# A change to a kernel

A Trainium2 kernel in raw Bass. Each change is traced through the code before it is run; then its result is given, and at the end why.

## The inputs

The reference program's inputs, by name, type and shape:

~~~text
x: float32 [10000, 1024]
src: int32 [12500]
dst: int32 [12500]
L0_gnn_W: float32 [1024, 1024]
L0_gnn_b: float32 [1024]
L0_ffn_ln_g: float32 [1024]
L0_ffn_ln_b: float32 [1024]
L0_ffn_w1: float32 [64, 1024]
L0_ffn_w2: float32 [1024, 64]
~~~

## The kernel

This version passes the check below. Parts that the changes do not touch are left out, as marked.

~~~python
from contextlib import ExitStack
import concourse.bass as bass
from concourse import mybir
from concourse.alu_op_type import AluOpType as ALU
F32, F16, BF16, I32 = mybir.dt.float32, mybir.dt.float16, mybir.dt.bfloat16, mybir.dt.int32
ACT = mybir.ActivationFunctionType
AX = mybir.AxisListType.X
RMAX = bass.bass_isa.ReduceOp.max
P = 128
N, D, H, E = 10000, 1024, 64, 12500
DC = D // P
TILES = -(-N // P)
LAST = TILES - 1
TAIL = N - LAST * P
PAIRS = -(-TILES // 2)
# ... lines 16 to 18 left out
EPS_LN = 1e-5
EPS_Q = 1e-5
QMAX = 127.0
MAGIC = 1.5 * 2.0 ** 23
ZS = 0.125
SAMPLE = 9
RANK1 = N * D - 10188799
RANK2 = N * H - 636799
# ... lines 27 to 32 left out
        self.slot, self.odd = c % 4, c % 2
        self.po = (c // 2) % 2
        self.last = isinstance(i, int) and 4 * i + c == LAST
# ... lines 36 to 39 left out
    def turn(self):
        return self.i + self.c // 4
# ... lines 42 to 44 left out
    def plus(self, n):
        return Tile(self.i, self.c + n)
    def within(self, lo, hi):
        return not isinstance(self.i, int) or lo <= self.t < hi
def after(eng, sem, n):
    if not isinstance(n, int) or n > 0:
        eng.wait_ge(sem, n)
# ... lines 52 to 54 left out
        eng.nop(nofuse=True)
class Steps:
    def __init__(self, eng, sem):
        self.eng, self.sem, self.base, self.n, self.outer = eng, sem, 0, 0, []
    def link(self, ins, alone=False):
        self.n += 1
        ins.then_inc(self.sem, 1)
        if alone:
            wait_alone(self.eng, self.sem, self.base + self.n)
        else:
            self.eng.wait_ge(self.sem, self.base + self.n)
    def enter(self, i, first, per):
        self.outer.append((self.base, self.n, per))
        self.base, self.n = self.base + self.n - first * per + per * i, 0
    def leave(self, turns):
        base, n, per = self.outer.pop()
        assert self.n == per, (self.n, per)
        self.base, self.n = base, n + turns * per
def build(nc, x_in, src_in, dst_in, w_in, b_in, lng_in, lnb_in, w1_in, w2_in, out):
    top = ExitStack()
    def dram(name, shape, dt=F32):
        return nc.dram_tensor(name, shape, dt, kind="Internal").ap()
    x1_dram, h2_dram = dram("x1_rows", (N, D)), dram("h2_rows", (N, D))
    dis_dram = dram("dis_table", (NPAD, 1))
    own_dram = dram("own_table", (NPAD, 1))
    def sb(ctx, name, shape, dt=F32):
        return ctx.enter_context(nc.sbuf_tensor(name, shape, dt))
    def ps(ctx, name, shape, dt=F32):
        return ctx.enter_context(nc.psum_tensor(name, shape, dt))
    def sem(ctx, name):
        return ctx.enter_context(nc.semaphore(name))
    iota = sb(top, "iota", [P, GROUP])
    ones = sb(top, "ones", [P, P])
# ... lines 88 to 91 left out
    edge_row = sb(top, "edge_row", [P, PAIRS], I32)
    edge_key = sb(top, "edge_key", [P, PAIRS])
# ... lines 94 to 100 stand in the diff
    amax = sb(top, "amax", [P, 2])
    wsc = sb(top, "wsc", [P, 1])
    kap = sb(top, "kap", [P, 8])
# ... lines 104 to 109 left out
    cand = sb(lay, "cand", [P, TILES * 8])
    over = sb(lay, "over", [P, TILES])
# ... lines 112 to 143 left out
        junk = sb(c, "junk_prep", [P, D], BF16)
# ... lines 145 to 150 left out
        s_const = sem(c, "constants_ready")
        s_hot, s_deg = sem(c, "degree_hots_ready"), sem(c, "degrees_counted")
        s_std, s_inv = sem(c, "degree_roots_ready"), sem(c, "degree_tables_ready")
        s_tot, s_off = sem(c, "group_counts_ready"), sem(c, "group_offsets_ready")
# ... lines 155 to 161 left out
        s_dve = sem(c, "prepare_dve_steps")
# ... lines 163 to 366 left out
    class Search:
# ... lines 368 to 376 left out
        def start(self, st):
            v = nc.vector
# ... lines 379 to 391 stand in the diff
                                              in1=self.bit[:, 0:1], op0=ALU.is_lt, op1=ALU.mult)
            st.link(last)
            for j in range(self.w):
                last = v.scalar_tensor_tensor(out=self.trial[:, j:j + 1], in0=self.trial[:, j:j + 1],
# ... lines 396 to 404 stand in the diff
    with ExitStack() as c:
        xs = sb(c, "xs", [P, 4, D])
# ... lines 407 to 419 left out
        sam = sb(c, "sam", [P, SAMPLE * 16])
        mask = sb(c, "mask", [P, D])
        top8 = sb(c, "top8", [P, 4, 8])
        junk = sb(c, "junk_layers", [P, D], BF16)
# ... lines 424 to 439 left out
        find = Search(c, "sample", 2)
        def steps_over(eng, body, first, lo, hi, last, st=None, per=0, between=None):
# ... lines 442 to 455 left out
        with nc.Block() as block:
            @block.sync
            def _(sp):
                def load(t):
                    after(sp, S["x1_ready"], t.t - 3)
                    rows = TAIL if t.last else P
                    if t.last:
                        src = x_in[LAST * P:N, :]
                    else:
                        src = x_in[bass.ds(t.t * P, P), :]
                    sp.dma_start(xs[0:rows, t.slot, :], src).then_inc(loaded[t.slot], 16)
                def place(t):
                    return (TAIL, slice(LAST * P, N)) if t.last else (P, bass.ds(t.t * P, P))
                def step(t):
                    rows, dst = place(t)
                    after(sp, S["x1_ready"], t.t + 1)
                    sp.dma_start(x1_dram[dst, :], x1[0:rows, t.odd, :]).then_inc(x1_out[t.odd], 16)
                    nxt = t.plus(4)
                    if nxt.within(0, TILES):
                        load(nxt)
                    if t.plus(-1).within(0, TILES):
                        store_h2(t.plus(-1))
# ... lines 478 to 623 left out
                def step(k):
                    t = k.plus(1)
                    if t.within(0, TILES):
                        turn_over(t)
                    if k.within(0, TILES):
                        multiply(k)
# ... lines 630 to 644 left out
            def _(dve):
# ... lines 646 to 663 left out
                def step(k):
# ... lines 665 to 703 left out
                    if t.within(0, TILES):
                        dve.wait_ge(S["abs_ready"], t.t + 1)
                        if isinstance(t.i, int) and t.t < SAMPLE:
                            v.max(sam[:, t.t * 16:t.t * 16 + 8], vsam[:, t.t, 0:512])
                            v.max(sam[:, t.t * 16 + 8:t.t * 16 + 16], vsam[:, t.t, 512:1024]).then_inc(S["kept"], 1)
                        else:
                            keep(t, vs[:, t.odd, :]).then_inc(S["kept"], 1)
                def bracket():
                    dve.wait_ge(S["kept"], SAMPLE)
                    find.start(st)
                    st.link(v.memset(find.k[:, 0:1], SLO))
# ... lines 715 to 721 stand in the diff
                        st.link(keep(Tile(0, k), vsam[:, k, :]))
                per = (2 * 4 + 2) + 4 + 2 * 4 + 2 * 2 + 2 * 4
                steps_over(dve, step, -3, LO, HI, LAST + 3, st=st, per=per, between=bracket)
    CT, CR = N // 125, 125
    with ExitStack() as c:
# ... lines 727 to 745 left out
        py = ps(c, "c_py", [P, DC, P])
        pp = ps(c, "c_pp", [CR, D])
        s_in, s_s, s_t, s_st, s_eye = (sem(c, "c_" + n) for n in ("edges_in", "s_in", "t_in", "stored", "eye_ready"))
        s_var, s_root, s_z, s_hot, s_a, s_as, s_y, s_ya, s_yt, s_yb, s_pp, s_res = (sem(c, "c_" + n) for n in (
            "stats_ready", "root_ready", "z_ready", "hots_ready", "counts_ready", "counts_copied", "part_ready",
            "part_added", "own_turned", "y_ready", "multiplied", "rows_ready"))
        s_dve = sem(c, "c_dve_steps")
        with nc.Block() as block:
# ... lines 754 to 756 left out
            def _(sp):
                with crowded(sp):
# ... lines 759 to 773 stand in the diff
            @block.gpsimd
            def _(pool):
                with crowded(pool):
                    nc.gpsimd.memset(eye[:, :], 0.0).then_inc(s_eye, 1)
                    pool.wait_ge(s_eye, 1)
                    nc.gpsimd.affine_select(out=eye[:, :], in_=eye[:, :], compare_op=ALU.not_equal, fill=1.0, base=0,
                                            pattern=[[-1, P]], channel_multiplier=1).then_inc(s_eye, 1)
            @block.scalar
            def _(act):
                with crowded(act):
                    with act.Fori(0, CT) as t:
                        with act.Fori(0, CT + 1) as s:
                            act.wait_ge(s_var, t * (CT + 2) + s + 1)
                            nc.scalar.activation(std[:, :], mv[:, 1:2], ACT.Sqrt, bias=eps_x[0:CR, 0:1]).then_inc(s_root, 1)
                        act.wait_ge(s_var, t * (CT + 2) + CT + 2)
                        nc.scalar.activation(std[:, :], mv[:, 1:2], ACT.Sqrt, bias=eps_xx[0:CR, 0:1],
                                             scale=1.0 + EPS_LN).then_inc(s_root, 1)
            @block.tensor
            def _(pe):
                with crowded(pe):
                    pe.wait_ge(s_eye, 2)
                    with pe.Fori(0, CT) as t:
                        with pe.Fori(0, CT) as s:
                            pe.wait_ge(s_hot, t * CT + s + 1)
# ... lines 798 to 801 left out
                            pe.wait_ge(s_as, t * CT + s + 1)
                            for d in range(DC):
# ... lines 804 to 810 stand in the diff
                        last.then_inc(s_yt, 1)
                        pe.wait_ge(s_yb, t + 1)
# ... lines 813 to 821 left out
            def _(dve):
# ... lines 823 to 838 left out
                def hot(n):
                    st.link(v.tensor_scalar(rel[:, n, :], ef[:, n, :], off[0:EP, n:n + 1], None, ALU.subtract))
# ... lines 841 to 846 stand in the diff
                    st.link(v.scalar_tensor_tensor(out=ef[:, 0, :], in0=own[:, :], scalar=-2.0 * N, in1=ef[:, 0, :],
                                                   op0=ALU.mult, op1=ALU.add))
                    st.link(v.memset(off[:, 0:1], 0.0))
                    with dve.Fori(0, CT) as t:
# ... lines 851 to 854 left out
                        with dve.Fori(0, CT) as s:
                            st.enter(s, 0, 8)
# ... lines 857 to 863 stand in the diff
                            dve.wait_ge(s_y, t * CT + s + 1)
                            st.link(v.tensor_tensor(yacc[:, :, :], py[:, :, 0:CR], yacc[:, :, :], ALU.add))
# ... lines 866 to 869 left out
                        normalise(xr[:, 0, :], wt[:, 0:1], z[:, :], t * (CT + 2) + CT + 1).then_inc(s_z, 1)
# ... lines 871 to 882 left out
                        v.tensor_tensor(res[:, 1, :], res[:, 1, :], lnb[0:CR, :], ALU.add).then_inc(s_res, 1)
                    st.leave(CT)
    with ExitStack() as c:
        part = sb(c, "part", [P, 4])
        tot = sb(c, "tot", [P, 4])
        chk = sb(c, "chk", [P, 6])
        junk = sb(c, "junk_range", [P, TILES * 8])
        find = Search(c, "range1", 1)
        psum = ps(c, "range1_sums", [P, 8])
        s_part, s_tot = sem(c, "range1_parts_ready"), sem(c, "range1_totals_ready")
        s_dve = sem(c, "range1_dve_steps")
        with nc.Block() as block:
            @block.tensor
# ... lines 896 to 903 stand in the diff
                st = Steps(dve, s_dve)
                v.tensor_reduce(part[:, 0:1], over[:, :], AX, ALU.add).then_inc(s_part, 1)
                dve.wait_ge(s_part, 1)
                v.tensor_scalar(junk[:, :], cand[:, :], brk[:, 1:2], None, ALU.is_equal, ALU.add,
                                accum_out=part[:, 1:2]).then_inc(s_part, 1)
                dve.wait_ge(s_part, 2)
                v.tensor_scalar(junk[:, :], cand[:, :], brk[:, 0:1], None, ALU.is_ge, ALU.add,
                                accum_out=part[:, 2:3]).then_inc(s_part, 1)
                dve.wait_ge(s_part, 3)
                v.tensor_scalar(junk[:, 0:TILES], cand[:, :].rearrange("p (t k) -> p t k", k=8)[:, :, 7], brk[:, 0:1], None,
                                ALU.is_ge, ALU.add, accum_out=part[:, 3:4]).then_inc(s_part, 1)
                dve.wait_ge(s_tot, 1)
# ... lines 916 to 920 left out
                st.link(v.tensor_tensor(chk[:, 2:3], tot[:, 2:3], find.k[:, :], ALU.is_lt))
                st.link(v.tensor_scalar(chk[:, 3:4], tot[:, 3:4], 0.0, None, ALU.is_gt))
# ... lines 923 to 933 stand in the diff
        junk = sb(c, "f_junk", [P, D])
        mask = sb(c, "f_mask", [P, D])
        find = Search(c, "full", 1, count_dt=F32)
        psum = ps(c, "full_sums", [P, 1])
        s_ld = [sem(c, f"full_loaded{i}") for i in range(2)]
        s_cnt, s_dve = sem(c, "full_counted_tiles"), sem(c, "full_dve_steps")
        with nc.Block() as block:
# ... lines 941 to 943 left out
            def _(sp):
                with uncovered(sp):
# ... lines 946 to 960 stand in the diff
                st = Steps(dve, s_dve)
                with uncovered(dve):
# ... lines 963 to 970 stand in the diff
                            v.tensor_scalar(mask[0:rows, :], junk[0:rows, :], find.trial[0:rows, 0:1].bitcast(F32), None,
                                            ALU.is_ge, ALU.add, accum_out=over[0:rows, col]).then_inc(s_cnt, 1)
                        with dve.Fori(0, LAST // 2) as i:
                            st.enter(i, 0, 2)
                            for u in range(2):
                                dve.wait_ge(s_ld[u], (r * (LAST // 2 + 1 - u) + i) * 16 + 16)
                                count(u, P, bass.ds(i * 2 + u, 1))
# ... lines 978 to 1004 stand in the diff
                        body(Tile(0, k))
                    with eng.Fori(1, 19) as i:
                        if st:
                            st.enter(i, 1, per)
                        for u in range(4):
                            body(Tile(i, u))
                    if st:
                        st.leave(18)
                    for k in range(76, TILES):
                        body(Tile(0, k))
                @block.sync
                def _(sp):
                    def load(t):
                        after(sp, s_q, t.t - 3)
                        if t.last:
# ... lines 1020 to 1042 stand in the diff
                            last = nc.tensor.matmul(pT[t.odd][:, d * P:(d + 1) * P], qs[:, t.odd, d * P:(d + 1) * P],
                                                    identb[:, :], start=True, stop=True, is_transpose=True)
# ... lines 1045 to 1075 stand in the diff
                    st = Steps(dve, s_dve)
                    st.link(v.tensor_scalar(kap[:, 2:3], amax[:, 0:1], EPS_Q, None, ALU.max))
                    st.link(v.reciprocal(kap[:, 3:4], kap[:, 2:3]))
# ... lines 1079 to 1227 stand in the diff
    import numpy as np
    from concourse.bass_utils import run_bass_kernel_spmd
# ... lines 1230 to 1237 left out
~~~

## The check

Each version is built for the chip and then run in the instruction-level simulator with its race detector on. The run must end, and the outputs must be finite and agree with the reference within bounds. A version can fail by a data race, a semaphore race, a deadlock, NaN or inf, wrong values, a read of memory that it has not written, or a refusal by the build. The simulator fills memory that was never written with NaN and refuses most reads of bytes that still belong to an earlier tile.

## Change 1, to the kernel above

~~~diff
--- before.py
+++ after.py
@@ -94,7 +94,7 @@
     w1T = sb(top, "w1T", [P, DC, H], BF16)
     w2T = sb(top, "w2T", [P, D], BF16)
     gam = sb(top, "gam", [P, 2])
-    flags = sb(top, "flags", [P, 2], I32)
+    flags = sb(top, "flags", [P, 3], I32)
     mag = sb(top, "mag", [P, 1])
     eps_x = sb(top, "eps_x", [P, 1])
     eps_xx = sb(top, "eps_xx", [P, 1])
@@ -379,13 +379,15 @@
             v.memset(self.trial[:, :], 1 << self.top_bit)
             v.memset(self.bit[:, 0:1], 1 << self.top_bit)
             st.link(v.memset(self.bit[:, 1:2], 1 << (self.top_bit - 1)))
-        def round(self, dve, st, total, n, count):
+        def round(self, dve, st, total, n, count, first=False):
             v = nc.vector
             for j in range(self.w):
                 last = count(self.cnt[:, j:j + 1], self.trial[:, j:j + 1].bitcast(F32))
                 if j < self.w - 1:
                     st.link(last)
             last.then_inc(self.counted, 1)
+            if not first:
+                st.link(v.tensor_scalar(self.bit[:, :], self.bit[:, :], 1, None, ALU.logical_shift_right))
             dve.wait_ge(self.summed, n + 1)
             for j in range(self.w):
                 last = v.scalar_tensor_tensor(out=self.less[:, j:j + 1], in0=total[:, j:j + 1], scalar=self.k[:, j:j + 1],
@@ -396,9 +398,20 @@
                                               scalar=self.less[:, j:j + 1], in1=self.bit[:, 1:2],
                                               op0=ALU.bitwise_xor, op1=ALU.bitwise_or)
             st.link(last)
-            st.link(v.tensor_scalar(self.bit[:, :], self.bit[:, :], 1, None, ALU.logical_shift_right))
         def steps(self):
             return self.w + 2
+        def rounds(self, dve, st, total, count):
+            self.round(dve, st, total, 0, count, first=True)
+            with dve.Fori(0, 6) as i:
+                st.enter(i, 0, 5 * self.steps())
+                for u in range(5):
+                    self.round(dve, st, total, i * 5 + (u + 1), count)
+            st.leave(6)
+        def sums(self, pe, total):
+            self.sum_up(pe, total, 0)
+            with pe.Fori(0, 6) as i:
+                for u in range(5):
+                    self.sum_up(pe, total, i * 5 + (u + 1))
         def sum_up(self, pe, total, n):
             pe.wait_ge(self.counted, n + 1)
             nc.tensor.matmul(total, self.ones[:, :], self.cnt[:, :], start=True, stop=True).then_inc(self.summed, 1)
@@ -715,7 +728,7 @@
                     st.link(v.memset(find.k[:, 1:2], SHI))
                     for n in range(18):
                         find.round(dve, st, zT[1][:, 0:2], n, lambda cnt, thr: v.tensor_scalar(
-                            mask[:, 0:SAMPLE * 16], sam[:, :], thr, None, ALU.is_ge, ALU.add, accum_out=cnt))
+                            mask[:, 0:SAMPLE * 16], sam[:, :], thr, None, ALU.is_ge, ALU.add, accum_out=cnt), first=(n == 0))
                     st.link(v.tensor_copy(brk[:, :], find.trial[:, :].bitcast(F32)))
                     v.tensor_scalar(nhigh[:, :], brk[:, 1:2], -1.0, None, ALU.mult).then_inc(S["bracket_ready"], 1)
                     for k in range(SAMPLE):
@@ -759,15 +772,15 @@
                     sp.dma_start(ei[:, 0, :], src_in.rearrange("(p c) -> p c", c=EC)).then_inc(s_in, 16)
                     sp.dma_start(ei[:, 1, :], dst_in.rearrange("(p c) -> p c", c=EC)).then_inc(s_in, 16)
                     with sp.Fori(0, CT) as t:
-                        sp.wait_ge(s_res, t)
+                        sp.wait_ge(s_res, t + 1)
                         sp.dma_start(xr[:, 0, :], x_in[bass.ds(t * CR, CR), :]).then_inc(s_t, 16)
                         sp.dma_start(wt[:, 0:1], own_dram[bass.ds(t * CR, CR), :]).then_inc(s_t, 16)
                         sp.dma_start(wt[:, 1:2], dis_dram[bass.ds(t * CR, CR), :]).then_inc(s_t, 16)
                         with sp.Fori(0, CT) as s:
-                            sp.wait_ge(s_z, t * (CT + 1) + s)
+                            sp.wait_ge(s_z, t * (CT + 1) + s + 1)
                             sp.dma_start(xr[:, 1, :], x_in[bass.ds(s * CR, CR), :]).then_inc(s_s, 16)
                             sp.dma_start(wt[:, 2:3], dis_dram[bass.ds(s * CR, CR), :]).then_inc(s_s, 16)
-                        sp.wait_ge(s_res, t + 1)
+                        sp.wait_ge(s_res, t + 2)
                         sp.dma_start(x1_dram[bass.ds(t * CR, CR), :], res[:, 0, :]).then_inc(s_st, 16)
                         sp.dma_start(h2_dram[bass.ds(t * CR, CR), :], res[:, 1, :]).then_inc(s_st, 16)
                         wait_alone(sp, s_st, 32 * t + 32)
@@ -804,7 +817,7 @@
                                 last = nc.tensor.matmul(py[:, d, 0:CR], z[:, d * P:(d + 1) * P], cnts[:, :],
                                                         start=True, stop=True)
                             last.then_inc(s_y, 1)
-                        pe.wait_ge(s_z, (t + 1) * (CT + 1))
+                        pe.wait_ge(s_z, (t + 1) * (CT + 1) + 1)
                         for d in range(DC):
                             last = nc.tensor.matmul(py[:, d, 0:CR], z[:, d * P:(d + 1) * P], eye[0:CR, 0:CR],
                                                     start=True, stop=True)
@@ -841,6 +854,8 @@
                     return v.tensor_tensor(hots[:, n, :, :], iota[0:EP, 0:CR].unsqueeze(1).broadcast_to([EP, EC, CR]),
                                            rel[:, n, :].unsqueeze(2).broadcast_to([EP, EC, CR]), ALU.is_equal)
                 with crowded(dve):
+                    v.engine_nop().then_inc(s_z, 1)
+                    v.engine_nop().then_inc(s_res, 1)
                     dve.wait_ge(s_in, 32)
                     st.link(v.tensor_copy(ef[:, :, :], ei[:, :, :]))
                     st.link(v.tensor_tensor(own[:, :], ef[:, 0, :], ef[:, 1, :], ALU.is_equal))
@@ -857,7 +872,7 @@
                             dve.wait_ge(s_s, (t * CT + s) * 32 + 32)
                             stats(xr[:, 1, :])
                             normalise(xr[:, 1, :], wt[:, 2:3], z[:, :], t * (CT + 2) + s + 1).then_inc(s_z, 1)
-                            dve.wait_ge(s_z, t * (CT + 1) + s + 1)
+                            dve.wait_ge(s_z, t * (CT + 1) + s + 2)
                             hot(1).then_inc(s_hot, 1)
                             dve.wait_ge(s_a, t * CT + s + 1)
                             v.tensor_copy(cnts[:, :], pa[:, :]).then_inc(s_as, 1)
@@ -896,8 +911,7 @@
             def _(pe):
                 pe.wait_ge(s_part, 4)
                 nc.tensor.matmul(psum[:, 0:4], ones[:, :], part[:, :], start=True, stop=True).then_inc(s_tot, 1)
-                with pe.Fori(0, 31) as n:
-                    find.sum_up(pe, psum[:, 4:5], n)
+                find.sums(pe, psum[:, 4:5])
             @block.vector
             def _(dve):
                 v = nc.vector
@@ -923,11 +937,8 @@
                 st.link(v.tensor_copy(chk[:, 4:5], flags[:, 0:1]))
                 st.link(v.tensor_reduce(flags[:, 1:2], chk[:, 1:5], AX, ALU.max))
                 find.start(st)
-                with dve.Fori(0, 31) as n:
-                    st.enter(n, 0, find.steps())
-                    find.round(dve, st, psum[:, 4:5], n, lambda cnt, thr: v.tensor_scalar(
-                        junk[:, :], cand[:, :], thr, None, ALU.is_ge, ALU.add, accum_out=cnt))
-                st.leave(31)
+                find.rounds(dve, st, psum[:, 4:5], lambda cnt, thr: v.tensor_scalar(
+                    junk[:, :], cand[:, :], thr, None, ALU.is_ge, ALU.add, accum_out=cnt))
                 st.link(v.tensor_copy(amax[:, 0:1], find.trial[:, 0:1].bitcast(F32)))
     with ExitStack() as c:
         hb = sb(c, "f_h2", [P, 2, D])
@@ -946,15 +957,14 @@
                     with sp.Fori(0, 31) as r:
                         with sp.Fori(0, LAST // 2) as i:
                             for u in range(2):
-                                sp.wait_ge(s_cnt, r * TILES + i * 2 + u)
+                                sp.wait_ge(s_cnt, r * TILES + i * 2 + (u + 1))
                                 sp.dma_start(hb[:, u, :], h2_dram[bass.ds((i * 2 + u) * P, P), :]).then_inc(s_ld[u], 16)
-                        sp.wait_ge(s_cnt, r * TILES + LAST)
+                        sp.wait_ge(s_cnt, r * TILES + (LAST + 1))
                         sp.dma_start(hb[0:TAIL, 0, :], h2_dram[LAST * P:N, :]).then_inc(s_ld[0], 16)
             @block.tensor
             def _(pe):
                 with uncovered(pe):
-                    with pe.Fori(0, 31) as n:
-                        find.sum_up(pe, psum[:, :], n)
+                    find.sums(pe, psum[:, :])
             @block.vector
             def _(dve):
                 v = nc.vector
@@ -963,8 +973,8 @@
                     find.start(st)
                     st.link(v.memset(find.k[:, :], float(RANK1)))
                     st.link(v.memset(over[:, :], 0.0), alone=True)
-                    with dve.Fori(0, 31) as r:
-                        st.enter(r, 0, find.steps() + LAST + 1)
+                    v.engine_nop().then_inc(s_cnt, 1)
+                    def scan(r, first):
                         def count(u, rows, col):
                             st.link(v.scalar_tensor_tensor(out=junk[0:rows, :], in0=hb[0:rows, u, :], scalar=-1.0,
                                                            in1=hb[0:rows, u, :], op0=ALU.mult, op1=ALU.max))
@@ -978,27 +988,38 @@
                         st.leave(LAST // 2)
                         dve.wait_ge(s_ld[0], (r * (LAST // 2 + 1) + LAST // 2) * 16 + 16)
                         count(0, TAIL, slice(LAST, TILES))
-                        dve.wait_ge(s_cnt, r * TILES + TILES)
-                        find.round(dve, st, psum[:, :], r, lambda cnt, thr: v.tensor_reduce(cnt, over[:, :], AX, ALU.add))
-                    st.leave(31)
+                        dve.wait_ge(s_cnt, r * TILES + (TILES + 1))
+                        find.round(dve, st, psum[:, :], r, lambda cnt, thr: v.tensor_reduce(cnt, over[:, :], AX, ALU.add),
+                                   first=first)
+                    scan(0, True)
+                    with dve.Fori(1, 31) as r:
+                        st.enter(r, 1, find.steps() + LAST + 1)
+                        scan(r, False)
+                    st.leave(30)
                     st.link(v.tensor_copy(amax[:, 0:1], find.trial[:, 0:1].bitcast(F32)))
     lay.close()
     GC = PAIRS * P
+    HALF = P // 2
     with ExitStack() as top2:
         G = sb(top2, "G", [P, GC])
-        GA = sb(top2, "GA", [P, GC])
+        cand2 = sb(top2, "cand2", [P, PAIRS * 16])
         with ExitStack() as c:
             hb = sb(c, "h_in", [P, 4, D])
             qs = sb(c, "h_q", [P, 2, D], BF16)
             qt = sb(c, "h_qT", [P, 2, D], BF16)
-            U = sb(c, "h_pre", [P, 2, P])
+            ga = sb(c, "h_abs", [P, 2, P])
+            top16 = sb(c, "h_top", [P, 2, 16])
             identb = sb(c, "h_ident", [P, P], BF16)
+            w1sum = sb(c, "h_w1sum", [P, H], BF16)
+            w1sumf = sb(c, "h_w1sumf", [P, H])
+            neg = sb(c, "h_neg", [P, P], BF16)
+            pos = sb(c, "h_pos", [P, 1])
             pT = [ps(c, f"h_pT{i}", [P, D], BF16) for i in range(2)]
             pu = [ps(c, f"h_pu{i}", [P, 512]) for i in range(2)]
             ld = [sem(c, f"h_loaded{i}") for i in range(4)]
-            s_id, s_kap, s_q, s_T, s_qt, s_u, s_U, s_G, s_dve = (sem(c, "h_" + n) for n in (
-                "ident_ready", "scales_ready", "q_ready", "turned", "qT_ready", "multiplied", "pre_ready",
-                "gelu_ready", "dve_steps"))
+            s_id, s_kap, s_r, s_q, s_T, s_qt, s_u, s_G, s_A, s_c, s_dve = (sem(c, "h_" + n) for n in (
+                "constants_ready", "scales_ready", "rounded", "q_ready", "turned", "qT_ready", "multiplied",
+                "gelu_ready", "abs_ready", "kept", "dve_steps"))
             with nc.Block() as block:
                 def tiles_over(eng, body, st=None, per=0):
                     for k in range(4):
@@ -1020,23 +1041,20 @@
                             sp.dma_start(hb[0:TAIL, t.slot, :], h2_dram[LAST * P:N, :]).then_inc(ld[t.slot], 16)
                         else:
                             sp.dma_start(hb[:, t.slot, :], h2_dram[bass.ds(t.t * P, P), :]).then_inc(ld[t.slot], 16)
-                    for k in range(4):
-                        load(Tile(0, k))
-                    with sp.Fori(1, 19) as i:
-                        for u in range(4):
-                            load(Tile(i, u))
-                    for k in range(76, TILES):
-                        load(Tile(0, k))
+                    tiles_over(sp, load)
                 @block.gpsimd
                 def _(pool):
                     nc.gpsimd.memset(identb[:, :], 0.0).then_inc(s_id, 1)
-                    nc.gpsimd.memset(GA[:, :], 0.0).then_inc(s_id, 1)
-                    pool.wait_ge(s_id, 2)
+                    nc.gpsimd.memset(cand2[:, :], 0.0).then_inc(s_id, 1)
+                    nc.gpsimd.memset(G[:, GC - P:GC], 0.0).then_inc(s_id, 1)
+                    nc.gpsimd.memset(neg[:, :], -128.0).then_inc(s_id, 1)
+                    nc.gpsimd.memset(pos[:, :], 128.0).then_inc(s_id, 1)
+                    pool.wait_ge(s_id, 5)
                     nc.gpsimd.affine_select(out=identb[:, :], in_=identb[:, :], compare_op=ALU.not_equal, fill=1.0, base=0,
                                             pattern=[[-1, P]], channel_multiplier=1).then_inc(s_id, 1)
                 @block.tensor
                 def _(pe):
-                    def step(t):
+                    def turn(t):
                         pe.wait_ge(s_q, t.t + 1)
                         after(pe, s_qt, t.t - 1)
                         for d in range(DC):
@@ -1045,31 +1063,42 @@
                         last.then_inc(s_T, 1)
                     def hidden(t):
                         pe.wait_ge(s_qt, t.t + 1)
-                        after(pe, s_U, t.half - 1)
+                        after(pe, s_G, t.half - 1)
                         rows = slice(t.odd * H, (t.odd + 1) * H)
+                        nc.tensor.matmul(pu[t.po][rows, 0:P], w1sum[:, :], neg[:, :], start=True, stop=False)
                         for d in range(DC):
                             last = nc.tensor.matmul(pu[t.po][rows, 0:P], w1T[:, d, :], qt[:, t.odd, d * P:(d + 1) * P],
-                                                    start=(d == 0), stop=(d == DC - 1))
+                                                    start=False, stop=(d == DC - 1))
                         last.then_inc(s_u, 1)
-                    pe.wait_ge(s_id, 3)
                     def both(t):
                         if t.plus(1).within(0, TILES):
-                            step(t.plus(1))
+                            turn(t.plus(1))
                         hidden(t)
-                    step(Tile(0, 0))
+                    pe.wait_ge(s_id, 6)
+                    pe.wait_ge(s_kap, 1)
+                    turn(Tile(0, 0))
                     tiles_over(pe, both)
                 @block.scalar
                 def _(act):
+                    def gelu(t):
+                        rows, n = (H, TAIL) if t.last else (P, P)
+                        act.wait_ge(s_u, 2 * t.half + (1 if t.last else 2))
+                        g = G[0:rows, bass.ds(t.half * P, n)]
+                        nc.scalar.activation(g, pu[t.po][0:rows, 0:n], ACT.Gelu, scale=kap[0:rows, 1:2]).then_inc(s_G, 1)
+                        after(act, s_c, t.half - 1)
+                        act.wait_ge(s_G, t.half + 1)
+                        nc.scalar.activation(ga[0:rows, t.po, 0:n], g, ACT.Abs).then_inc(s_A, 1)
                     def step(t):
                         act.wait_ge(s_T, t.t + 1)
                         after(act, s_u, t.t - 1)
-                        nc.scalar.activation(qt[:, t.odd, :], pT[t.odd][:, :], ACT.Copy).then_inc(s_qt, 1)
-                        if t.odd or t.last:
-                            rows, n = (H, TAIL) if t.last else (P, P)
-                            act.wait_ge(s_U, t.half + 1)
-                            nc.scalar.activation(G[0:rows, bass.ds(t.half * P, n)], U[0:rows, t.po, 0:n], ACT.Gelu)\
-                                .then_inc(s_G, 1)
+                        nc.scalar.activation(qt[:, t.odd, :], pT[t.odd][:, :], ACT.Relu, bias=pos[:, 0:1]).then_inc(s_qt, 1)
+                        if t.odd and t.plus(-2).within(0, TILES):
+                            gelu(t.plus(-2))
+                    act.wait_ge(s_id, 6)
+                    act.wait_ge(s_kap, 1)
                     tiles_over(act, step)
+                    gelu(Tile(0, 77))
+                    gelu(Tile(0, 78))
                 @block.vector
                 def _(dve):
                     v = nc.vector
@@ -1079,149 +1108,213 @@
                     st.link(v.tensor_scalar(kap[:, 0:1], kap[:, 3:4], QMAX, None, ALU.mult))
                     st.link(v.reciprocal(kap[:, 3:4], kap[:, 0:1]))
                     st.link(v.tensor_tensor(kap[:, 1:2], kap[:, 3:4], gam[:, 0:1], ALU.mult))
-                    dve.wait_ge(s_id, 2)
-                    def sizes(t, rows, n):
-                        dve.wait_ge(s_G, t.half + 1)
-                        g = G[0:rows, bass.ds(t.half * P, n)]
-                        v.scalar_tensor_tensor(out=GA[0:rows, bass.ds(t.half * P, n)], in0=g, scalar=-1.0, in1=g,
-                                               op0=ALU.mult, op1=ALU.max)
+                    st.link(v.tensor_reduce(w1sumf[:, :], w1T[:, :, :].rearrange("p k h -> p h k"), AX, ALU.add))
+                    v.tensor_copy(w1sum[:, :], w1sumf[:, :]).then_inc(s_kap, 1)
+                    dve.wait_ge(s_id, 6)
+                    def rounded(t):
+                        dve.wait_ge(ld[t.slot], 16 * t.turn + 16)
+                        v.tensor_scalar(hb[:, t.slot, :], hb[:, t.slot, :], kap[:, 0:1], MAGIC, ALU.mult, ALU.add)\
+                            .then_inc(s_r, 1)
+                    def bounded(t):
+                        dve.wait_ge(s_r, t.t + 1)
+                        after(dve, s_T, t.t - 1)
+                        v.tensor_scalar(qs[:, t.odd, :], hb[:, t.slot, :], -MAGIC, QMAX, ALU.add, ALU.min).then_inc(s_q, 1)
+                    def largest(t):
+                        rows = H if t.last else P
+                        dve.wait_ge(s_A, t.half + 1)
+                        if t.last:
+                            st.link(v.max(top16[0:rows, t.po, 0:8], ga[0:rows, t.po, 0:TAIL]))
+                        else:
+                            v.max(top16[:, t.po, 0:8], ga[:, t.po, 0:HALF])
+                            st.link(v.max(top16[:, t.po, 8:16], ga[:, t.po, HALF:P]), alone=True)
+                        n = 8 if t.last else 16
+                        v.tensor_copy(cand2[0:rows, bass.ds(t.half * 16, n)], top16[0:rows, t.po, 0:n]).then_inc(s_c, 1)
                     def step(t):
-                        dve.wait_ge(ld[t.slot], 16 * t.turn + 16)
-                        st.link(v.tensor_scalar(hb[:, t.slot, :], hb[:, t.slot, :], kap[:, 0:1], MAGIC, ALU.mult, ALU.add))
-                        st.link(v.tensor_scalar(hb[:, t.slot, :], hb[:, t.slot, :], MAGIC - 128.0, MAGIC + 127.0,
-                                                ALU.max, ALU.min))
-                        after(dve, s_T, t.t - 1)
-                        v.tensor_scalar(qs[:, t.odd, :], hb[:, t.slot, :], -MAGIC, None, ALU.add).then_inc(s_q, 1)
-                        b = t.plus(-2)
-                        if t.odd and b.within(0, TILES):
-                            pre(b, P)
-                        b = t.plus(-4)
-                        if t.odd and b.within(0, TILES):
-                            sizes(b, P, P)
-                    def pre(t, rows):
-                        dve.wait_ge(s_u, 2 * t.half + (2 if rows == P else 1))
-                        after(dve, s_G, t.half - 1)
-                        v.tensor_scalar(U[0:rows, t.po, :], pu[t.po][0:rows, 0:P], kap[0:rows, 1:2], None,
-                                        ALU.mult).then_inc(s_U, 1)
-                    tiles_over(dve, step, st, 8)
-                    pre(Tile(0, 77), P)
-                    sizes(Tile(0, 75), P, P)
-                    pre(Tile(0, 78), H)
-                    sizes(Tile(0, 77), P, P)
-                    sizes(Tile(0, 78), H, TAIL)
+                        if t.plus(1).within(0, TILES):
+                            rounded(t.plus(1))
+                        bounded(t)
+                        if t.odd and t.plus(-4).within(0, TILES):
+                            largest(t.plus(-4))
+                    rounded(Tile(0, 0))
+                    tiles_over(dve, step, st, 2)
+                    for k in (75, 77, 78):
+                        largest(Tile(0, k))
+        RES = 32
+        xres = sb(top2, "x1_resident", [P, RES, D])
         with ExitStack() as c:
-            junk = sb(c, "r2_junk", [P, GC], BF16)
+            junk = sb(c, "r2_junk", [P, PAIRS * 16], BF16)
+            chk = sb(c, "r2_chk", [P, 2])
             find = Search(c, "range2", 1)
-            psum = ps(c, "range2_sums", [P, 1])
-            s_dve = sem(c, "range2_dve_steps")
+            psum = ps(c, "range2_sums", [P, 2])
+            s_res, s_chk, s_tot, s_dve = (sem(c, "range2_" + n) for n in ("x1_loaded", "full_chunks", "full_total", "dve_steps"))
             with nc.Block() as block:
+                @block.sync
+                def _(sp):
+                    for k in range(RES):
+                        sp.dma_start(xres[:, k, :], x1_dram[k * P:(k + 1) * P, :]).then_inc(s_res, 16)
+                    sp.wait_ge(s_res, 16 * RES)
                 @block.tensor
                 def _(pe):
-                    with pe.Fori(0, 31) as n:
-                        find.sum_up(pe, psum[:, :], n)
+                    find.sums(pe, psum[:, 0:1])
+                    pe.wait_ge(s_chk, 1)
+                    nc.tensor.matmul(psum[:, 1:2], ones[:, :], chk[:, 0:1], start=True, stop=True).then_inc(s_tot, 1)
                 @block.vector
                 def _(dve):
                     v = nc.vector
                     st = Steps(dve, s_dve)
                     find.start(st)
                     st.link(v.memset(find.k[:, :], float(RANK2)))
-                    with dve.Fori(0, 31) as n:
-                        st.enter(n, 0, find.steps())
-                        find.round(dve, st, psum[:, :], n, lambda cnt, thr: v.tensor_scalar(
-                            junk[:, :], GA[:, :], thr, None, ALU.is_ge, ALU.add, accum_out=cnt))
-                    st.leave(31)
-                    st.link(v.tensor_scalar(kap[:, 2:3], find.trial[:, 0:1].bitcast(F32), EPS_Q, None, ALU.max))
+                    find.rounds(dve, st, psum[:, 0:1], lambda cnt, thr: v.tensor_scalar(
+                        junk[:, :], cand2[:, :], thr, None, ALU.is_ge, ALU.add, accum_out=cnt))
+                    st.link(v.tensor_copy(amax[:, 1:2], find.trial[:, 0:1].bitcast(F32)))
+                    v.tensor_scalar(junk[:, 0:2 * PAIRS], cand2[:, :].rearrange("p (t k) -> p t k", k=8)[:, :, 7], amax[:, 1:2],
+                                    None, ALU.is_ge, ALU.add, accum_out=chk[:, 0:1]).then_inc(s_chk, 1)
+                    dve.wait_ge(s_tot, 1)
+                    st.link(v.tensor_scalar(flags[:, 2:3], psum[:, 1:2], 0.0, None, ALU.is_gt))
+        with ExitStack() as c:
+            junk = sb(c, "g_junk", [P, D])
+            hits = sb(c, "g_hits", [P, D], BF16)
+            part = sb(c, "g_parts", [P, GC // D])
+            find = Search(c, "fullg", 1, count_dt=F32)
+            psum = ps(c, "fullg_sums", [P, 1])
+            s_dve = sem(c, "fullg_dve_steps")
+            with nc.Block() as block:
+                def uncovered2(eng):
+                    return eng.If(eng.value_load(flags[0:1, 2:3], min_val=0, max_val=1) > 0)
+                @block.tensor
+                def _(pe):
+                    with uncovered2(pe):
+                        find.sums(pe, psum[:, 0:1])
+                @block.vector
+                def _(dve):
+                    v = nc.vector
+                    st = Steps(dve, s_dve)
+                    with uncovered2(dve):
+                        find.start(st)
+                        st.link(v.memset(find.k[:, :], float(RANK2)))
+                        def scan(n, first):
+                            for k in range(GC // D):
+                                g = G[:, k * D:(k + 1) * D]
+                                st.link(v.scalar_tensor_tensor(out=junk[:, :], in0=g, scalar=-1.0, in1=g,
+                                                               op0=ALU.mult, op1=ALU.max))
+                                st.link(v.tensor_scalar(hits[:, :], junk[:, :], find.trial[:, 0:1].bitcast(F32), None,
+                                                        ALU.is_ge, ALU.add, accum_out=part[:, k:k + 1]))
+                            find.round(dve, st, psum[:, :], n, lambda cnt, thr: v.tensor_reduce(cnt, part[:, :], AX, ALU.add),
+                                       first=first)
+                        scan(0, True)
+                        with dve.Fori(1, 31) as n:
+                            st.enter(n, 1, find.steps() + 2 * (GC // D))
+                            scan(n, False)
+                        st.leave(30)
+                        st.link(v.tensor_copy(amax[:, 1:2], find.trial[:, 0:1].bitcast(F32)))
+        with ExitStack() as c:
+            xb = sb(c, "o_x1", [P, 2, D])
+            ob = sb(c, "o_out", [P, 4, D])
+            qf = sb(c, "o_qf", [P, P])
+            q2 = sb(c, "o_q", [P, 2, P], BF16)
+            po = [ps(c, f"o_po{i}", [P, D]) for i in range(4)]
+            ld = [sem(c, f"o_loaded{i}") for i in range(2)]
+            MIXED = RES // 2
+            TURNS = -(-TILES // 4)
+            ldt = [sem(c, f"o_tail_loaded{i}") for i in range(2 * (TURNS - MIXED))]
+            sd = [sem(c, f"o_stored{i}") for i in range(4)]
+            s_q, s_m, s_o, s_dve = (sem(c, "o_" + n) for n in ("q_ready", "multiplied", "out_ready", "dve_steps"))
+            def tail(j):
+                return isinstance(j, int) and j >= MIXED
+            def pair_of(j, h):
+                return 2 * j + h if tail(j) else j + MIXED * h
+            def tile_of(j, u):
+                return pair_of(j, u // 2) * 2 + u % 2
+            def rows_of(j, u):
+                t = tile_of(j, u)
+                return (TAIL, slice(LAST * P, N)) if isinstance(t, int) and t == LAST else (P, bass.ds(t * P, P))
+            def turns_over(eng, body, st=None, per=0):
+                for u in range(4):
+                    body(0, u)
+                with eng.Fori(1, MIXED - 1) as j:
+                    if st:
+                        st.enter(j, 1, per)
+                    for u in range(4):
+                        body(j, u)
+                if st:
+                    st.leave(MIXED - 2)
+                for n in range(4 * (MIXED - 1), TILES):
+                    body(n // 4, n % 4)
+            with nc.Block() as block:
+                @block.sync
+                def _(sp):
+                    def load(j, u):
+                        rows, src = rows_of(j, u)
+                        if tail(j):
+                            n = 4 * (j - MIXED) + u
+                            if n == 0:
+                                sp.wait_ge(s_o, RES)
+                            sp.dma_start(xres[0:rows, n, :], x1_dram[src, :]).then_inc(ldt[n // 2], 16)
+                        elif u >= 2:
+                            after(sp, s_o, 4 * j + u - 3)
+                            sp.dma_start(xb[:, u - 2, :], x1_dram[src, :]).then_inc(ld[u - 2], 16)
+                    turns_over(sp, load)
+                @block.scalar
+                def _(act):
+                    def store(j, u):
+                        act.wait_ge(s_o, 4 * j + u + 1)
+                        rows, dst = rows_of(j, u)
+                        act.dma_start(out[dst, :], ob[0:rows, u, :]).then_inc(sd[u], 16)
+                    turns_over(act, store)
+                    for s in range(4):
+                        act.wait_ge(sd[s], 16 * len(range(s, TILES, 4)))
+                @block.tensor
+                def _(pe):
+                    def step(j, u):
+                        h = u // 2
+                        pe.wait_ge(s_q, 2 * j + h + 1)
+                        after(pe, s_o, 4 * j + u - 3)
+                        rows = slice((u % 2) * H, (u % 2 + 1) * H)
+                        for n in range(2):
+                            last = nc.tensor.matmul(po[u][:, n * 512:(n + 1) * 512], q2[rows, h, :],
+                                                    w2T[rows, n * 512:(n + 1) * 512], start=True, stop=True)
+                        last.then_inc(s_m, 1)
+                    turns_over(pe, step)
+                @block.vector
+                def _(dve):
+                    v = nc.vector
+                    st = Steps(dve, s_dve)
+                    st.link(v.tensor_scalar(kap[:, 2:3], amax[:, 1:2], EPS_Q, None, ALU.max))
                     st.link(v.reciprocal(kap[:, 3:4], kap[:, 2:3]))
                     st.link(v.tensor_scalar(kap[:, 4:5], kap[:, 3:4], QMAX, None, ALU.mult))
                     st.link(v.reciprocal(kap[:, 3:4], kap[:, 4:5]))
                     st.link(v.tensor_tensor(kap[:, 5:6], kap[:, 3:4], gam[:, 1:2], ALU.mult))
-        with ExitStack() as c:
-            xb = sb(c, "o_x1", [P, 4, D])
-            ob = sb(c, "o_out", [P, 4, D])
-            qf = sb(c, "o_qf", [P, P])
-            q2 = sb(c, "o_q", [P, 2, P], BF16)
-            po = [ps(c, f"o_po{i}", [P, D]) for i in range(4)]
-            ld = [sem(c, f"o_loaded{i}") for i in range(4)]
-            sd = [sem(c, f"o_stored{i}") for i in range(4)]
-            s_q, s_m, s_o, s_dve = (sem(c, "o_" + n) for n in ("q_ready", "multiplied", "out_ready", "dve_steps"))
-            with nc.Block() as block:
-                @block.sync
-                def _(sp):
-                    def load(t):
-                        after(sp, s_o, t.t - 3)
-                        if t.last:
-                            sp.dma_start(xb[0:TAIL, t.slot, :], x1_dram[LAST * P:N, :]).then_inc(ld[t.slot], 16)
-                        else:
-                            sp.dma_start(xb[:, t.slot, :], x1_dram[bass.ds(t.t * P, P), :]).then_inc(ld[t.slot], 16)
-                    for k in range(4):
-                        load(Tile(0, k))
-                    with sp.Fori(1, 19) as i:
-                        for u in range(4):
-                            load(Tile(i, u))
-                    for k in range(76, TILES):
-                        load(Tile(0, k))
-                @block.scalar
-                def _(act):
-                    def store(t):
-                        act.wait_ge(s_o, t.t + 1)
-                        if t.last:
-                            act.dma_start(out[LAST * P:N, :], ob[0:TAIL, t.slot, :]).then_inc(sd[t.slot], 16)
-                        else:
-                            act.dma_start(out[bass.ds(t.t * P, P), :], ob[:, t.slot, :]).then_inc(sd[t.slot], 16)
-                    with act.Fori(0, 19) as i:
-                        for u in range(4):
-                            store(Tile(i, u))
-                    for k in range(76, TILES):
-                        store(Tile(0, k))
-                    for s in range(4):
-                        act.wait_ge(sd[s], 16 * len(range(s, TILES, 4)))
-                @block.tensor
-                def _(pe):
-                    def step(t):
-                        pe.wait_ge(s_q, t.half + 1)
-                        after(pe, s_o, t.t - 3)
-                        rows = slice(t.odd * H, (t.odd + 1) * H)
-                        for h in range(2):
-                            last = nc.tensor.matmul(po[t.slot][:, h * 512:(h + 1) * 512], q2[rows, t.po, :],
-                                                    w2T[rows, h * 512:(h + 1) * 512], start=True, stop=True)
-                        last.then_inc(s_m, 1)
-                    for k in range(4):
-                        step(Tile(0, k))
-                    with pe.Fori(1, 19) as i:
-                        for u in range(4):
-                            step(Tile(i, u))
-                    for k in range(76, TILES):
-                        step(Tile(0, k))
-                @block.vector
-                def _(dve):
-                    v = nc.vector
-                    st = Steps(dve, s_dve)
-                    def quantise(t):
-                        rows, n = (H, TAIL) if t.last else (P, P)
-                        after(dve, s_q, t.half)
-                        st.link(v.tensor_scalar(qf[0:rows, 0:n], G[0:rows, bass.ds(t.half * P, n)], kap[0:rows, 4:5], MAGIC,
+                    def quantise(j, h):
+                        pair = pair_of(j, h)
+                        last = isinstance(pair, int) and pair == PAIRS - 1
+                        rows, n = (H, TAIL) if last else (P, P)
+                        after(dve, s_q, 2 * j + h)
+                        st.link(v.tensor_scalar(qf[0:rows, 0:n], G[0:rows, bass.ds(pair * P, n)], kap[0:rows, 4:5], MAGIC,
                                                 ALU.mult, ALU.add))
                         st.link(v.tensor_scalar(qf[0:rows, 0:n], qf[0:rows, 0:n], MAGIC - 128.0, MAGIC + 127.0, ALU.max, ALU.min))
-                        after(dve, s_m, 2 * t.half - 2)
-                        v.tensor_scalar(q2[0:rows, t.po, 0:n], qf[0:rows, 0:n], -MAGIC, None, ALU.add).then_inc(s_q, 1)
-                    def step(t):
-                        if t.odd == 0:
-                            nxt = t.plus(2)
-                            if nxt.within(0, TILES):
-                                quantise(nxt)
-                        dve.wait_ge(s_m, t.t + 1)
-                        dve.wait_ge(ld[t.slot], 16 * t.turn + 16)
-                        after(dve, sd[t.slot], 16 * t.turn)
-                        v.scalar_tensor_tensor(out=ob[:, t.slot, :], in0=po[t.slot][:, :], scalar=kap[:, 5:6],
-                                               in1=xb[:, t.slot, :], op0=ALU.mult, op1=ALU.add).then_inc(s_o, 1)
-                    quantise(Tile(0, 0))
-                    with dve.Fori(0, 19) as i:
-                        st.enter(i, 0, 4)
-                        for u in range(4):
-                            step(Tile(i, u))
-                    st.leave(19)
-                    for k in range(76, TILES):
-                        step(Tile(0, k))
+                        after(dve, s_m, 4 * j + 2 * h - 2)
+                        v.tensor_scalar(q2[0:rows, h, 0:n], qf[0:rows, 0:n], -MAGIC, None, ALU.add).then_inc(s_q, 1)
+                    def step(j, u):
+                        if u == 0 and not (isinstance(j, int) and 2 * j + 1 >= PAIRS):
+                            quantise(j, 1)
+                        if u == 2 and not (isinstance(j, int) and 2 * j + 2 >= PAIRS):
+                            quantise(j + 1, 0)
+                        dve.wait_ge(s_m, 4 * j + u + 1)
+                        if tail(j):
+                            n = 4 * (j - MIXED) + u
+                            both = 2 if tile_of(j, u) // 2 * 2 + 1 < TILES else 1
+                            dve.wait_ge(ldt[n // 2], 16 * both)
+                            x = xres[:, n, :]
+                        elif u >= 2:
+                            dve.wait_ge(ld[u - 2], 16 * j + 16)
+                            x = xb[:, u - 2, :]
+                        else:
+                            x = xres[:, bass.ds(2 * j + u, 1), :].rearrange("p a d -> p (a d)")
+                        after(dve, sd[u], 16 * j)
+                        v.scalar_tensor_tensor(out=ob[:, u, :], in0=po[u][:, :], scalar=kap[:, 5:6],
+                                               in1=x, op0=ALU.mult, op1=ALU.add).then_inc(s_o, 1)
+                    quantise(0, 0)
+                    turns_over(dve, step, st, 4)
     top.close()
 def kernel(x, src, dst, L0_gnn_W, L0_gnn_b, L0_ffn_ln_g, L0_ffn_ln_b, L0_ffn_w1, L0_ffn_w2):
     import concourse.bacc as bacc
~~~

### Trace

1. The hunks, in order.
 - `flags` grows to three columns.
 - `round` moves the `bit` shift from its end to just after the count, skipped when `first`. `rounds` and `sums` are new: one round, then 6 turns of 5.
 - The bracket passes `first=(n == 0)`.
 - In the crowded path, waits on `s_z` and `s_res` rise by one and two `engine_nop` increments are added.
 - range1 and full use `rounds`, `sums` and `scan`; `s_cnt` waits rise by one, with a nop.
 - The hidden phase drops `GA` and `U` and adds `cand2`, `ga`, `top16`, `w1sum`, `neg`, `pos`, and semaphores `s_r`, `s_A`, `s_c`.
 - range2 searches `cand2`, loads `xres` and sets `flags[:, 2:3]`; a conditional full search of `G` follows.
 - The output phase mixes 32 resident tiles, `xb` loads and a tail.

2. `round` and `Steps`. Does the link count still match? With w=1 a later round links the shift, `less` and `trial`: 3 = `steps()`. With w=2 it adds one count link: 4. The first round has one fewer and lies outside every `enter`. `rounds` enters with 5·3=15 and leaves 6 turns; 1+30=31 rounds as before. Values: old round n shifted after use, new round n+1 shifts before use, so rounds see the same bits. The shift follows the linked `trial` write, and the next read of `bit` follows the shift's own link. `sums` calls n = 0, then i·5+u+1 = 1..30. Matmul n+1 waits `counted` n+2, which the DVE posts after its read of the earlier total was linked. Closed.

3. Crowded path. The nops make `s_z` and `s_res` 1. At t=0, s=0, SP waits `s_res` 1 and `s_z` 1, both met by the nops; the first `normalise` cannot precede them because it needs SP's load. At s=1 SP waits 2: nop plus one normalise. DVE waits `s+2`, PE waits (CT+1)+1=82 at t=0: 81 normalises and the nop. The result store waits `t + 2`. The unprinted lines of this block are unchanged; those printed agree.

4. Full path. TILES=79, LAST=78. `s_cnt` for tile k of round r is awaited at 79r+k+1, the tail at 79r+79, the round at 79r+80; with the nop each means what it did. Links per `scan`: 39·2 + 1 + 3 = 82 = `find.steps() + LAST + 1`. `st.enter(r, 1, ...)` subtracts one turn, right for a loop from 1, and `leave(30)` matches.

5. Hidden arithmetic. Is clamping only above before the transpose correct? `qs` = min(q,127), then Relu(q+128) gives max(q,-128)+128, within 0..255, exact in BF16. A larger negative may round in BF16 but becomes 0. The first matmul adds -128 times the sum of `w1sum` over partitions, undoing the offset. `w1sumf` is fp32; the BF16 copy is exact if weights are small integers, which the `gam` scale suggests but no printed line shows. The group starts on that matmul and continues with `start=False`. By the Trainium skill's PSUM page, a start clears bits only on the quadrants written, so rows 0–63 and 64–127 of one bank stay independent.

6. Constants. GpSimd increments `s_id` five times, waits 5, then posts 6; PE, ACT and DVE wait 6. `w1sum` and `kap[:, 1:2]` are covered by `s_kap` 1, awaited on PE and ACT. `G[:, 4992:5120]` is zeroed before ACT writes rows 0–63, columns 4992–5007.

7. Hidden slots. `hidden` waits `s_G >= half-1`, so `pu[po]` was read by GELU two halves earlier. ACT at t=3 does gelu(1), awaiting `s_u` 2; at t=77 gelu(75); then 77 and 78 (awaiting 79). All 40 halves appear. `ga[po]` is rewritten after `s_c >= half-1`. Is `top16[po]` overwritten while an old copy reads it? DVE awaits `s_A` half+1, and that Abs awaited `s_c` half-1, so the copy of half-2 has ended. `rounded` runs one tile ahead and `bounded` awaits `s_r` t+1. Link count: two `largest` per four tiles, `per` 2.

8. Deadlock there? gelu for half h follows relu(2h+3) and needs hidden(2h+1), which needs `s_G` h-1 and turn(2h+2); neither needs a later ACT step. DVE's `largest` for h stands at step 2h+5 and needs ACT step 2h+3, whose inputs come from DVE step 2h+3 or earlier. At the end gelu(78) waits `s_c` 38, supplied by largest(75), which needs only gelu(75), issued at ACT step 77. No cycle.

9. range2. `cand2` is zeroed, then filled 16 columns a half (8 on rows 0–63 for the last). The strided view has 80 columns = `2 * PAIRS`, fitting `junk` of 640. `chk[:, 0:1]` is written before `s_chk`. The PE's second `psum` write follows that, after DVE's linked reads of column 0. If any eighth candidate reaches the threshold, the full search recounts `G`: 5 chunks, 10 links plus 3, matching `enter`. All of `G` is written.

10. Output tiles. Turns 0..15: u<2 takes tiles 2j+u (0..31) from `xres`, u≥2 tiles 32..63 via `xb`. Turns 16..19 take 64..78 into `xres` slots 0..14. SP reaches those loads only after `s_o` 60 (j=15, u=3), so slots 0..15 were read by turn 7. `ldt[n//2]` is awaited at 32 for both DMAs, 16 for n=14. `xb[u-2]` waits `4j+u-3`, the end of its prior use. The last tile reads partitions 16–127 left from tile 14: written, finite, not stored.

11. Output handshakes. `quantise(j,h)` waits `s_m` 4j+2h-2, the last PE read of `q2[h]`; `s_q` order is 2j+h. At j=19 pair 39 is quantised at u=0 and nothing at u=2. Four links a turn over 14 turns agree. `po[u]` and `ob[u]` wait `4j+u-3` and 16j.

12. Space. Bytes in the output phase: `xres` 131072, `G` 20480, `cand2` 2560, `xb` 8192, `ob` 16384, `qf` and `q2` 1024: 179712, about 175.5 KiB. The SBUF page gives about 208 KiB usable, leaving some 32 KiB for the `top` buffers, whose printed ones are a few KiB; the rest are left out.

13. Weighing. No fault is found. The riskiest new access is the tail load over resident `xres` slots, closed by `sp.wait_ge(s_o, RES)` and the earlier waits on `s_o`. Residual doubt lies in the unprinted `top` sizes and in how the race detector sees the nops. The forecast is a pass.

Verdict before the run: it passes the check (chance of passing: 80 in 100).

### Result

The version passed the check.

## Why change 1 passed

A near version was refused by the build:

~~~text
ValueError: Not accumulating in float32! This might be a precision bug. Fix or silence `with nc.allow_low_precision(reason=...):`
  line 1327, in kernel: build(nc, *ins, out)
  line 1101, in build: @block.vector
  line 1110, in _: v.tensor_reduce(w1sum[:, :], w1T[:, :, :].rearrange("p k h -> p h k"), AX, ALU.add).then_inc(s_kap, 1)
~~~

From that version to this one:

~~~diff
--- before.py
+++ after.py
@@ -1012,4 +1012,5 @@
             identb = sb(c, "h_ident", [P, P], BF16)
             w1sum = sb(c, "h_w1sum", [P, H], BF16)
+            w1sumf = sb(c, "h_w1sumf", [P, H])
             neg = sb(c, "h_neg", [P, P], BF16)
             pos = sb(c, "h_pos", [P, 1])
@@ -1108,5 +1109,6 @@
                     st.link(v.reciprocal(kap[:, 3:4], kap[:, 0:1]))
                     st.link(v.tensor_tensor(kap[:, 1:2], kap[:, 3:4], gam[:, 0:1], ALU.mult))
-                    v.tensor_reduce(w1sum[:, :], w1T[:, :, :].rearrange("p k h -> p h k"), AX, ALU.add).then_inc(s_kap, 1)
+                    st.link(v.tensor_reduce(w1sumf[:, :], w1T[:, :, :].rearrange("p k h -> p h k"), AX, ALU.add))
+                    v.tensor_copy(w1sum[:, :], w1sumf[:, :]).then_inc(s_kap, 1)
                     dve.wait_ge(s_id, 6)
                     def rounded(t):
~~~

The easiest place to break is the column sum that cancels the new +128 offset. `act` now writes `Relu` of the value plus `pos` into `qt`, so `pu` needs the correction matmul of `w1sum` against `neg`. PE consumes `w1sum` in BF16, so a direct reduction into it would be natural.

The near version did that: `v.tensor_reduce(w1sum[:, :], ...)` with `ALU.add`. The build stopped at that line with "Not accumulating in float32!". The rule comes from that message: an adding `tensor_reduce` whose output is not float32 is refused unless low precision is explicitly allowed. No program was produced.

Here the reduction writes `w1sumf`, declared `sb(c, "h_w1sumf", [P, H])`, whose default type is F32. It is ordered by `st.link`, and then `v.tensor_copy(w1sum[:, :], w1sumf[:, :]).then_inc(s_kap, 1)` narrows it. PE waits `s_kap` 1 before its first matmul, so the copy is ordered too.

The near version's run settles only the refusal. Whether its BF16 sum would also have given wrong values is not run.

The other risks close in the code: shifted `s_cnt`, `s_z` and `s_res` counts balance with the `engine_nop` increments, and `xres` slots 0 to 14 are refilled only after `s_o` reaches `RES`.

On a chip. No chip run of this version is shown, and a pass in the simulator leaves that open.

The trace in hindsight. The forecast was right. Step 5 came nearest to the deciding line: "w1sumf is fp32; the BF16 copy". It treated this as a question of exact values and never tested the builder's float32 accumulation check. Steps 2 to 4 and 7 to 11 closed the semaphore and slot risks.

Recounted: 82 links per looped `scan` of the full path, `s_z` 82 at t=0, `s_u` 79 at the end, 179712 bytes.

Step 5's integer weights are a guess and step 12's remaining `top` buffers are left out. The pass settles that the space sufficed and that the values stayed within bounds. The nops stand under `crowded` and `uncovered`, and nothing printed shows that the run entered those branches, so it does not settle how the race detector sees them. It does not show that the weights are integers.

To carry over. When a change adds a `tensor_reduce` with `ALU.add` for a BF16 operand, check the dtype of the reduction's own output: it should be float32, with a separate ordered copy narrowing it, or the build refuses the kernel unless low precision is explicitly allowed.
